# A change to a kernel

A Trainium2 kernel in raw Bass. Each change is traced through the code before it is run; then its result is given, and at the end why.

## The inputs

From the reference program:

~~~python
kernel_name = 'mk_audio_tower_d4_tok_audfeat256_r4_ff6eda'
~~~

The reference program's inputs, by name, type and shape:

~~~text
x: float32 [4, 750, 64]
L0_tok_w_real: float32 [64, 64, 16]
L0_tok_w_imag: float32 [64, 64, 16]
L0_tok_phases: float32 [16]
L0_attn_f_in_w: float32 [256, 64]
L0_attn_f_conv_w: float32 [128, 4]
L0_attn_f_conv_b: float32 [128]
L0_attn_f_xproj_w: float32 [36, 128]
L0_attn_f_dt_w: float32 [128, 4]
L0_attn_f_dt_b: float32 [128]
L0_attn_f_A_log: float32 [128, 16]
L0_attn_f_D: float32 [128]
L0_attn_f_out_w: float32 [64, 128]
L0_attn_b_in_w: float32 [256, 64]
L0_attn_b_conv_w: float32 [128, 4]
L0_attn_b_conv_b: float32 [128]
L0_attn_b_xproj_w: float32 [36, 128]
L0_attn_b_dt_w: float32 [128, 4]
L0_attn_b_dt_b: float32 [128]
L0_attn_b_A_log: float32 [128, 16]
L0_attn_b_D: float32 [128]
L0_attn_b_out_w: float32 [64, 128]
L0_ffn_Wq_pk: float32 [64, 512]
L0_ffn_pk_keys: float32 [2, 64, 8, 32]
L0_ffn_Wq: float32 [64, 512]
L0_ffn_keys_table: float32 [32768, 64]
L0_ffn_values_table: float32 [32768, 64]
L0_ffn_Wo: float32 [512, 64]
L1_attn_A: float32 [64]
L1_attn_B: float32 [64, 64]
L1_attn_C: float32 [64, 64]
L1_attn_h0: float32 [64]
L1_ffn_gamma: float32 [64]
L1_ffn_beta: float32 [64]
L1_ffn_Wr: float32 [64, 8]
L1_ffn_br: float32 [8]
L1_ffn_W1: float32 [8, 64, 128]
L1_ffn_b1: float32 [8, 128]
L1_ffn_W2: float32 [8, 128, 64]
L1_ffn_b2: float32 [8, 64]
L2_attn_wq: float32 [1024, 64]
L2_attn_wkv: float32 [128, 64]
L2_attn_wo: float32 [64, 1024]
L2_attn_q_norm_w: float32 [64]
L2_attn_k_norm_w: float32 [64]
L2_ffn_gate_w: float32 [64, 8]
L2_ffn_gate_b: float32 [8]
L2_ffn_w1: float32 [8, 64, 256]
L2_ffn_b1: float32 [8, 256]
L2_ffn_w2: float32 [8, 256, 64]
L2_ffn_b2: float32 [8, 64]
L3_attn_Wqk: float32 [128, 64]
L3_attn_Wv: float32 [64, 64]
L3_attn_Wpos: float32 [8, 3]
L3_attn_bpos: float32 [8]
L3_attn_Wproj: float32 [64, 64]
L3_attn_bproj: float32 [64]
L3_attn_gating: float32 [8]
L3_ffn_gate_w: float32 [64, 8]
L3_ffn_gate_b: float32 [8]
L3_ffn_W1: float32 [8, 64, 128]
L3_ffn_b1: float32 [8, 128]
L3_ffn_W2: float32 [8, 128, 64]
L3_ffn_b2: float32 [8, 64]
~~~

## The kernel

This version passes the check below. Parts that the changes do not touch are left out, as marked.

~~~python
import numpy as np
import concourse.bass as bass
from concourse import mybir
from concourse.alu_op_type import AluOpType as ALU
ACT = mybir.ActivationFunctionType
AX = mybir.AxisListType
F32 = mybir.dt.float32
BF16 = mybir.dt.bfloat16
U32 = mybir.dt.uint32
I32 = mybir.dt.int32
P = 128
B = 4
S_IN = 750
TAPS = 16
T = S_IN - TAPS + 1
NT = -(-T // P)
TP = NT * P
TAIL = T - (NT - 1) * P
TW = 736
D = 64
XC = TP + TAPS + 1
# ... lines 22 to 24 left out
DI, DS, DTR, DC = 128, 16, 4, 4
PH, NK, DK, TOPK = 8, 64, 32, 16
NKV = NK * NK
ROW = [TOPK // (a + 1) for a in range(TOPK)]
START = [sum(ROW[:a]) for a in range(TOPK)]
NCAND = sum(ROW)
GROUPS = [(a, ROW.count(ROW[a]), ROW[a]) for a in range(TOPK) if a == 0 or ROW[a] != ROW[a - 1]]
E = 8
CAP = -(-5 * B * T // (4 * E))
# ... lines 34 to 45 stand in the diff
    w |= {"pk_wq": (D, PH * D), "pk_wo": (P, 4 * D)}
    w |= {"ssm_A": (D, 1), "ssm_h0": (D, 1), "ssm_B": (D, D), "ssm_C": (D, D)}
    w |= {"gamma": (P, D), "beta": (P, D)}
    for m, f in (("m1", 128), ("m2", 256), ("m3", 128)):
        w |= {m + "_g": (D + 1, E), m + "_w1": (D, E * f), m + "_b1": (P, E * f // P), m + "_w2": (P, E * f // P * D),
# ... lines 51 to 57 stand in the diff
    return {"cv_r": (P, TAPS // 2 * D), "cv_i": (P, TAPS // 2 * D), "cv_ph": (P, TAPS // 2),
            "pk_q": (DK, 2 * PH * D), "pk_k": (DK, 2 * PH * NK)}
def columns(layout):
    at, place = 0, {}
    for name, (rows, cols) in layout.items():
        place[name] = (rows, at, cols)
        at += cols
    return place, at
class Core:
    def __init__(self, nc):
# ... lines 68 to 70 left out
        self.ps = nc.alloc_psum_tensor("psum", [P, 8, 512], F32)
        self.kept = {}
        self.last = None
        def sb(name, shape, dt=F32):
            return nc.alloc_sbuf_tensor(name, shape, dt)
# ... lines 76 to 88 left out
        self.yT = sb("normed_T", [D + 1, TP])
# ... lines 90 to 93 left out
        self.arena = sb("arena", [P, ARENA])
        self.at = 0
        self.kv = sb("gathered", [P, NT, 2, PH * D])
        self.poso = self.kv[:, :, :, :].rearrange("p t s n -> p (t s n)")[:, 0:B * NT * D].rearrange(
            "p (b t d) -> p b t d", b=B, t=NT)
        self.pv = sb("product_values", [P, NT, PH * D])
        n = NT * PH * TOPK
        self.idx, self.idx_next = sb("rows", [P, n], I32), sb("rows_next", [P, 2, n], I32)
        self.wgt, self.wgt_next = sb("row_weights", [P, n]), sb("row_weights_next", [P, 2, n])
        self.fetch = Fetch(self)
    def W(self, name):
        rows, at, cols = self.place[name]
        return self.w[0:rows, at:at + cols]
    def take(self, cols, rows=P, dt=F32):
        at = self.at
        self.at += cols
        assert self.at <= ARENA, (self.at, ARENA)
        v = self.arena[0:rows, at:at + cols]
        return v if dt == F32 else v.bitcast(dt)
    def free(self, at=0):
        self.at = at
    def sems(self, stage, names):
        if stage not in self.kept:
            self.kept[stage] = [self.nc.alloc_semaphore(f"{stage}_{n}") for n in names]
        return self.kept[stage]
# ... lines 119 to 125 left out
HALF = TOPK // 2
SLOTS = 4
LEAD = 2
class Fetch:
    def __init__(self, c):
        self.c = c
        self.rows = [c.nc.alloc_sbuf_tensor(f"fetched_{s}", [P, HALF, 2 * D], F32) for s in range(SLOTS)]
        self.part = c.nc.alloc_sbuf_tensor("fetched_sum", [P, 2 * D], F32)
        self.landed = [c.nc.alloc_semaphore(f"rows_landed_{s}") for s in range(SLOTS)]
        self.used, self.chain = c.nc.alloc_semaphore("rows_used"), c.nc.alloc_semaphore("rows_chain")
# ... lines 136 to 142 left out
    def limit(self):
        return min(self.total, self.eaten + LEAD) * HALF if self.active else 0
    def issue(self, pool, upto, most=1 << 30):
        c = self.c
        while self.active and self.started < upto and most:
            f, k = divmod(self.started, HALF)
            s = f % SLOTS
            if f >= SLOTS and k == 0:
                pool.wait_ge(self.used, f - SLOTS + 1)
            n = f // 2 * TOPK + f % 2 * HALF + k
            pool.indirect_dma_start(self.rows[s][:, k, :], None, self.table,
                                    bass.IndirectOffsetOnAxis(ap=c.idx[:, n:n + 1], axis=0)).then_inc(self.landed[s], 16)
            self.started += 1
            most -= 1
# ... lines 157 to 163 left out
    def link(self, dve, ins):
        self.links += 1
        ins.then_inc(self.chain, 1)
        dve.wait_ge(self.chain, self.links)
    def eat(self, dve):
# ... lines 169 to 177 left out
        nc.vector.tensor_reduce(part if f % 2 else o, rs, AX.X, ALU.add).then_inc(self.used, 1)
# ... lines 179 to 182 left out
    def finish(self):
# ... lines 184 to 186 left out
            def _(dve):
                while self.eaten < self.total:
                    self.eat(dve)
            @block.gpsimd
            def _(pool):
                c.clear(pool, c.last)
                self.issue(pool, self.total * HALF)
                for s in range(SLOTS):
                    pool.wait_ge(self.landed[s], 16 * HALF * (self.total // SLOTS))
        with c.nc.Block() as block:
            @block.gpsimd
            def _(pool):
                pool.dma_reset(range(self.landed[0].num, self.landed[-1].num + 1))
                pool.sem_clear(range(self.landed[0].num, self.chain.num + 1))
        c.last = None
        self.active = False
def linker(eng, sem, start=0):
    n = [start]
    def link(ins):
        n[0] += 1
        ins.then_inc(sem, 1)
        eng.wait_ge(sem, n[0])
    return link
def bc(ap, shape, axis):
    return ap.unsqueeze(axis).to_broadcast(shape)
def setup(c, weights, raw):
# ... lines 213 to 216 left out
    def R(name):
        rows, at, cols = place[name]
# ... lines 219 to 221 left out
    loaded, chain, trig, folded, anz, gz = c.sems("setup", ["loaded", "chain", "trig", "folded", "A", "gate"])
    with nc.Block() as block:
        @block.sync
        def _(sp):
            sp.dma_start(rw[:, :], raw).then_inc(loaded, 16)
            sp.dma_start(c.w[:, :], weights).then_inc(loaded, 16)
        @block.scalar
        def _(act):
            act.wait_ge(loaded, 32)
            for k, d in enumerate("fb"):
                act.activation(c.An[:, k, :], c.W(d + "_alog"), ACT.Exp).then_inc(anz, 1)
            act.activation(c.sg[:, :], c.W("ga_g"), ACT.Sigmoid).then_inc(gz, 1)
            act.wait_ge(trig, 1)
            act.activation(tr[2], tr[0], ACT.Sin, scale=TWO_PI).then_inc(trig, 1)
            act.activation(tr[3], tr[1], ACT.Sin, scale=TWO_PI).then_inc(trig, 1)
# ... lines 237 to 248 left out
            link(nc.vector.tensor_copy(c.bselb[:, :], c.W("bsel")))
# ... lines 250 to 268 left out
        def _(pe):
            pe.wait_ge(loaded, 32)
            for n in range(2 * PH):
                last = pe.matmul(c.ps[0:D, n // PH, n % PH * NK:(n % PH + 1) * NK], R("pk_q")[:, n * D:(n + 1) * D],
                                 R("pk_k")[:, n * NK:(n + 1) * NK], start=True, stop=True)
            last.then_inc(folded, 1)
    c.last = "setup"
TWO_PI = 6.283185307179586
ROUND = 12582912.0
def conv(c, x, b):
# ... lines 279 to 281 left out
    loaded, made = c.sems("conv", ["loaded", "made"])
    with nc.Block() as block:
        @block.sync
        def _(sp):
            sp.dma_start(xT[:, 0:XC - 1], x[bass.ds(b * P, P), :]).then_inc(loaded, 16)
        @block.tensor
        def _(pe):
            pe.wait_ge(loaded, 16)
            for i in range(NT):
                for m in range(TAPS // 2):
                    last = pe.matmul(c.ps[:, 0, i * D:(i + 1) * D], xT[:, i * P + 2 * m:(i + 1) * P + 2 * m],
                                     c.convw[:, m, :], start=(m == 0), stop=(m == TAPS // 2 - 1))
            last.then_inc(made, 1)
        @block.vector
        def _(dve):
            c.fetch.hook(dve, 8)
            c.fetch.hook(dve, 8)
            dve.wait_ge(made, 1)
            nc.vector.tensor_copy(c.h[:, :, :].rearrange("p t d -> p (t d)"), c.ps[:, 0, 0:NT * D])
        @block.gpsimd
        def _(pool):
            c.clear(pool, c.last)
            c.fetch.issue(pool, c.fetch.limit())
    c.last = "conv"
def norm(c, src, affine=None, stage="ln"):
    nc = c.nc
    chain, var, root, normed, turned = c.sems(stage, ["chain", "var", "root", "normed", "turned"])
# ... lines 309 to 311 left out
    with nc.Block() as block:
        @block.vector
        def _(dve):
# ... lines 315 to 320 left out
            nc.vector.tensor_scalar(v, s, 1.0 / D, LN_EPS, ALU.mult, ALU.add).then_inc(var, 1)
            dve.wait_ge(root, 1)
            link(nc.vector.reciprocal(r, std))
            if affine:
                link(nc.vector.tensor_tensor(c.y[:, :, :], c.y[:, :, :], bc(r, full, 2), ALU.mult))
                link(nc.vector.tensor_tensor(c.y[:, :, :], c.y[:, :, :], bc(affine[0], full, 1), ALU.mult))
                nc.vector.tensor_tensor(c.y[:, :, :], c.y[:, :, :], bc(affine[1], full, 1), ALU.add).then_inc(normed, 1)
# ... lines 328 to 331 left out
        def _(pe):
            pe.wait_ge(normed, 1)
            for i in range(NT):
                last = pe.transpose(c.ps[0:D, i // 4, i % 4 * P:(i % 4 + 1) * P], c.y[:, i, :], c.W("ident"))
                if i in (3, NT - 1):
                    last.then_inc(turned, 1)
        @block.scalar
        def _(act):
            act.wait_ge(var, 1)
            nc.scalar.activation(std, v, ACT.Sqrt).then_inc(root, 1)
            for k, (lo, hi) in enumerate(((0, 4), (4, NT))):
                act.wait_ge(turned, k + 1)
                nc.scalar.activation(c.yT[0:D, lo * P:hi * P], c.ps[0:D, k, 0:(hi - lo) * P], ACT.Copy)
        @block.gpsimd
        def _(pool):
            c.clear(pool, c.last)
            c.fetch.issue(pool, c.fetch.limit())
    c.last = stage
def mamba(c):
# ... lines 351 to 354 left out
    xc, sz, dt, dtx = (c.take(TW) for _ in range(4))
    bcb = c.take(TW // 2, 96, BF16)
    dA = [c.take(TW) for _ in range(2)]
    dBu = [c.take(TW) for _ in range(2)]
# ... lines 359 to 365 left out
    (chain, padded, projected, evacuated, convolved, activated, low, lowcopied, dtproj, soft, dtready,
     split, bready, cready, decay, inp, state, outp, summed, gated, aready, prod) = c.sems("mamba", [
# ... lines 368 to 370 left out
    def two(bank, rows=P):
        return c.ps[0:rows, bank:bank + 2, 0:H]
    def halves(v, rows=P):
        return v.rearrange("p (s n) -> p s n", s=2)
    sums = []
    with nc.Block() as block:
        @block.tensor
        def _(pe):
            for k, d in enumerate("fb"):
                if k:
                    pe.wait_ge(outp, DS)
# ... lines 382 to 414 left out
            pe.wait_ge(outp, 2 * DS)
# ... lines 416 to 421 left out
        def _(act):
            for k, d in enumerate("fb"):
# ... lines 424 to 427 left out
                nc.scalar.activation(halves(xin[:, DC - 1:]), two(0), ACT.Copy).then_inc(evacuated, 1)
                act.wait_ge(projected, 2 * k + 2)
                nc.scalar.activation(halves(sz), two(2), ACT.Silu).then_inc(activated, 1)
                act.wait_ge(convolved, 3 * k + 3)
                nc.scalar.activation(xc, v, ACT.Silu, bias=c.W(d + "_cb")).then_inc(activated, 1)
                act.wait_ge(low, k + 1)
                nc.scalar.activation(halves(dlow), two(4, DTR), ACT.Copy).then_inc(lowcopied, 1)
                act.wait_ge(dtproj, k + 1)
                nc.scalar.activation(halves(ea), two(0), ACT.Abs, bias=c.W(d + "_dtb")).then_inc(aready, 1)
                nc.scalar.activation(halves(eb), two(0), ACT.Relu, bias=c.W(d + "_dtb")).then_inc(soft, 1)
                act.wait_ge(aready, 3 * k + 1)
                nc.scalar.activation(ec, ea, ACT.Exp, scale=-1.0).then_inc(aready, 1)
                act.wait_ge(aready, 3 * k + 2)
                nc.scalar.activation(ed, ec, ACT.Ln, bias=1.0).then_inc(aready, 1)
                act.wait_ge(dtready, k + 1)
                for n in range(DS):
# ... lines 444 to 446 left out
                    nc.scalar.activation(dA[g % 2], dt, ACT.Exp, scale=c.An[:, k, n:n + 1]).then_inc(decay, 1)
        @block.vector
        def _(dve):
            link = linker(dve, chain)
            for k, d in enumerate("fb"):
# ... lines 452 to 459 left out
                for j in range(DC - 1):
                    nc.vector.scalar_tensor_tensor(out=v, in0=xin[:, j:j + TW], scalar=cw[:, j:j + 1], in1=v,
                                                   op0=ALU.mult, op1=ALU.add).then_inc(convolved, 1)
                    dve.wait_ge(convolved, 3 * k + j + 1)
                dve.wait_ge(low, k + 1)
                if k:
                    dve.wait_ge(cready, DS)
                link(nc.vector.tensor_copy(halves(bcb[0:32, :]), two(6, 32)))
                link(nc.vector.tensor_tensor(halves(r1), two(6, 32), halves(bcb[0:32, :]), ALU.subtract))
                link(nc.vector.tensor_copy(mid, r1))
                link(nc.vector.tensor_tensor(r2, r1, mid, ALU.subtract))
                link(nc.vector.tensor_copy(bcb[32:64, :], mid))
                nc.vector.tensor_copy(bcb[64:96, :], r2).then_inc(split, 1)
                dve.wait_ge(aready, 3 * k + 3)
                dve.wait_ge(soft, k + 1)
# ... lines 475 to 488 stand in the diff
                        dve.wait_ge(summed, (g - 2) // DS * (DS + 1) + (g - 2) % DS + 2)
                    nc.vector.tensor_tensor(halves(hc[g % 2]), halves(hs[g % 2]), two(o + 2), ALU.mult).then_inc(outp, 1)
                    sums.append((c.fetch.eaten * HALF, c.fetch.limit()))
                    c.fetch.hook(dve, 1.7)
            dve.wait_ge(prod, 1)
            hf = c.h[:, :, :].rearrange("p t d -> p (t d)")
            link(nc.vector.tensor_tensor(hf, hf, c.ps[:, 0, 0:NT * D], ALU.add))
            link(nc.vector.tensor_tensor(c.h[:, :, :], c.h[:, :, :], c.y[:, :, :], ALU.add))
        @block.gpsimd
        def _(pool):
            c.clear(pool, c.last)
            nc.gpsimd.memset(xin[:, 0:DC - 1], 0.0).then_inc(padded, 1)
            for k in range(2):
                nc.gpsimd.memset(yd[k][:, TW:TP], 0.0).then_inc(padded, 1)
            for k, d in enumerate("fb"):
# ... lines 504 to 506 left out
                for n in range(DS):
# ... lines 508 to 510 left out
                    pool.wait_ge(summed, k * (DS + 1) + n + 1)
                    nc.gpsimd.tensor_tensor(yacc, yacc, hc[g % 2], ALU.add).then_inc(summed, 1)
                    c.fetch.issue(pool, sums[g][1], most=2)
                pool.wait_ge(summed, (k + 1) * (DS + 1))
                nc.gpsimd.tensor_tensor(yd[k][:, 0:TW], yacc, sz, ALU.mult).then_inc(gated, 1)
            c.fetch.issue(pool, c.fetch.limit())
    c.last = "mamba"
def topk(c, b):
# ... lines 519 to 522 left out
    rest = c.take(2 * PH * NK).rearrange("p (s h k) -> p s h k", s=2, h=PH)
# ... lines 524 to 530 left out
    pos = c.take(PH * TOPK, dt=U32).rearrange("p (h k) -> p h k", h=PH)
# ... lines 532 to 536 left out
    chain, scored, copied, taken, shift, expd = c.sems("topk", ["chain", "scored", "copied", "taken", "shift", "exp"])
    def largest(dve, link, lists):
        for src, _, top, _ in lists:
# ... lines 540 to 542 left out
        for src, left, top, _ in lists:
# ... lines 544 to 546 left out
        for _, left, top, _ in lists:
# ... lines 548 to 555 left out
    with nc.Block() as block:
        @block.tensor
        def _(pe):
            for i in range(NT):
                if i >= 2:
                    pe.wait_ge(copied, i - 1)
                for s in range(2):
                    last = pe.matmul(c.ps[:, i % 2 * 2 + s, :], c.yT[0:D, i * P:(i + 1) * P],
                                     c.fold[:, s, :, :].rearrange("p h k -> p (h k)"), start=True, stop=True)
                last.then_inc(scored, 1)
        @block.scalar
        def _(act):
            for i in range(NT):
                act.wait_ge(scored, i + 1)
                if i >= 2:
                    act.wait_ge(taken, i - 1)
                nc.scalar.activation(sim[i % 2].rearrange("p (s n) -> p s n", s=2),
                                     c.ps[:, i % 2 * 2:i % 2 * 2 + 2, :], ACT.Copy).then_inc(copied, 1)
# ... lines 574 to 579 left out
        def _(dve):
            link = linker(dve, chain)
            nc.vector.tensor_copy(c.hall[:, one(b), :], c.h[:, :, :].rearrange("p t d -> p (t d)").unsqueeze(1))
            for i in range(NT):
                dve.wait_ge(copied, i + 1)
# ... lines 585 to 603 left out
                nc.vector.tensor_tensor(shifted, best, best[:, :, 0:1].to_broadcast([P, PH, TOPK]),
                                        ALU.subtract).then_inc(shift, 1)
# ... lines 606 to 623 left out
        def _(pool):
            c.clear(pool, c.last)
            c.fetch.issue(pool, c.fetch.limit())
    c.last = "topk"
def pk_project(c, kv, q, kT):
    nc = c.nc
    made, copied = c.sems("pkp", ["made", "copied"])
    n_units = 2 * (PH // 2) + 2 * (PH // 2)
    with nc.Block() as block:
        @block.tensor
        def _(pe):
            u = 0
            for hp in range(PH // 2):
                for s in range(2):
                    if u >= 4:
                        pe.wait_ge(copied, u - 3)
                    pe.matmul(c.ps[:, u % 4, 0:TP // 2], c.W("pk_wq")[:, hp * P:(hp + 1) * P],
                              c.yT[0:D, s * TP // 2:(s + 1) * TP // 2], start=True, stop=True).then_inc(made, 1)
                    u += 1
            for hp in range(PH // 2):
                for s in range(2):
                    pe.wait_ge(copied, u - 3)
# ... lines 646 to 648 left out
                    last.then_inc(made, 1)
                    u += 1
        @block.scalar
        def _(act):
            for u in range(n_units):
                act.wait_ge(made, u + 1)
                hp, s = u % 8 // 2, u % 2
                dst = (q[:, s * NT // 2:(s + 1) * NT // 2, hp, :] if u < 8 else
                       kT[:, hp, s * TP // 2:(s + 1) * TP // 2].rearrange("p (t n) -> p t n", n=P))
                nc.scalar.activation(dst, c.ps[:, u % 4, 0:TP // 2].rearrange("p (t n) -> p t n", n=P), ACT.Copy,
                                     scale=(float(D) ** -0.5 if u < 8 else 1.0)).then_inc(copied, 1)
        @block.vector
        def _(dve):
            nc.vector.tensor_copy(c.pv[:, :, :], c.kv[:, :, 1, :])
        @block.gpsimd
        def _(pool):
            c.clear(pool, c.last)
            c.fetch.issue(pool, c.fetch.limit())
    c.last = "pkp"
def attention(c, heads, span, q, k, v, dv, out, masks=None, rowscale=None, finish=None, pos=None):
    nc = c.nc
    at = c.at
    wide = max(min(span(j)[1] * P, T) - span(j)[0] * P for j in range(NT))
    wide = -(-wide // P) * P
    units = [(j, h) for j in range(NT) for h in range(heads)]
# ... lines 674 to 678 left out
    lin = [c.take(wide) for _ in range(2)] if pos else None
# ... lines 680 to 682 left out
    chain, scored, biased, expd, tready, copy_a, copy_v, summed, normed, linear, lift, back = c.sems(
# ... lines 684 to 691 left out
    def cols(j):
        t0, t1 = span(j)
        return min(t1 * P, T) - t0 * P
# ... lines 695 to 706 left out
    def rows(t):
        return min(P, T - t * P)
    with nc.Block() as block:
        @block.tensor
        def _(pe):
            def scores(u):
# ... lines 713 to 727 left out
                last.then_inc(scored, 1)
# ... lines 729 to 770 left out
        def copy(eng, n):
# ... lines 772 to 775 left out
            parts = [(a, b, P)] if rows(b - 1) == P else [(a, b - 1, P), (b - 1, b, rows(b - 1))]
            ins = None
            for x, y, r in parts:
# ... lines 779 to 781 left out
                if n % 2 == 0:
                    ins = nc.scalar.activation(dst, src, ACT.Copy)
                else:
                    ins = nc.vector.tensor_copy(dst, src)
            ins.then_inc((copy_a, copy_v)[n % 2], 1)
        @block.scalar
        def _(act):
            def lift_sums(j):
                act.wait_ge(summed, of[(j + 1) * heads - 1][-1] + 1)
# ... lines 791 to 803 stand in the diff
                nc.scalar.activation(probs[u % 2][:, 0:w], sc[u % 2][:, 0:w] if pos else S(u, w), ACT.Exp,
                                     bias=nb[:, u:u + 1], scale=rowscale(h, j) if rowscale else 1.0,
                                     accum_out=zs[:, u:u + 1]).then_inc(expd, 1)
                if u:
                    for n in of[u - 1]:
                        if n % 2 == 0:
# ... lines 810 to 817 left out
        def _(dve):
# ... lines 819 to 829 left out
            for u, (j, h) in enumerate(units):
                w = cols(j)
                if pos:
                    dve.wait_ge(linear, u + 1)
                    if u >= 2:
                        dve.wait_ge(expd, u - 1)
                    nc.vector.scalar_tensor_tensor(out=sc[u % 2][:, 0:w], in0=pos.dist2(j), scalar=pos.w2(h),
                                                   in1=lin[u % 2][:, 0:w], op0=ALU.mult, op1=ALU.add).then_inc(scored, 1)
                dve.wait_ge(scored, u + 1)
# ... lines 839 to 842 left out
                else:
                    nc.vector.tensor_reduce(nb[:, u:u + 1], src, AX.X, ALU.max, negate=True).then_inc(biased, 1)
# ... lines 845 to 856 left out
        def _(pool):
            c.clear(pool, c.last)
            c.fetch.issue(pool, c.fetch.limit())
    c.last = "attention"
    c.free(at)
def project(c, src, weight, chunks, bias=None):
    nc = c.nc
    at = c.at
    width = src.shape[2] // chunks
    turned = [c.take(4 * P) for _ in range(2)]
    chain, tready, copied, done = c.sems("project", ["chain", "turned", "copied", "done"])
# ... lines 868 to 871 left out
    with nc.Block() as block:
        @block.tensor
        def _(pe):
            def product(n):
                i, a, b = groups[n]
                pe.wait_ge(copied, n + 1)
# ... lines 878 to 881 left out
            for n, (i, a, b) in enumerate(groups):
                if n >= 2:
                    pe.wait_ge(copied, n - 1)
# ... lines 885 to 892 left out
        def _(act):
            for n, (i, a, b) in enumerate(groups):
                act.wait_ge(tready, n + 1)
                if n >= 2:
                    act.wait_ge(done, n - 1)
                nc.scalar.activation(turned[n % 2][0:width, 0:(b - a) * P], c.ps[0:width, n % 2, 0:(b - a) * P],
                                     ACT.Copy).then_inc(copied, 1)
        @block.vector
        def _(dve):
            link = linker(dve, chain)
            if bias is not None:
                link(nc.vector.tensor_tensor(c.h[:, :, :], c.h[:, :, :], bc(bias, [P, NT, D], 1), ALU.add))
            for _ in groups:
                c.fetch.hook(dve, 1.6)
            dve.wait_ge(done, len(groups))
            hf = c.h[:, :, :].rearrange("p t d -> p (t d)")
            nc.vector.tensor_tensor(hf, hf, c.ps[:, 7, 0:NT * D], ALU.add)
        @block.gpsimd
        def _(pool):
            c.clear(pool, c.last)
            c.fetch.issue(pool, c.fetch.limit())
    c.last = "project"
    c.free(at)
def ssm(c):
# ... lines 917 to 919 left out
    made, ran, out, zero = c.sems("ssm", ["made", "ran", "out", "zero"])
    with nc.Block() as block:
        @block.tensor
        def _(pe):
            for s in range(2):
                last = pe.matmul(c.ps[0:D, s, 0:TW // 2], c.W("ssm_B"), c.yT[0:D, s * (TW // 2):(s + 1) * (TW // 2)],
                                 start=True, stop=True)
            last.then_inc(made, 1)
            pe.wait_ge(ran, 2)
            pe.wait_ge(zero, 1)
            for i in range(NT):
                last = pe.matmul(c.ps[:, 2, i * D:(i + 1) * D], st[:, i * P:(i + 1) * P], c.W("ssm_C"),
                                 start=True, stop=True)
            last.then_inc(out, 1)
        @block.vector
        def _(dve):
            dve.wait_ge(made, 1)
            a = c.W("ssm_A").to_broadcast([D, TW // 2])
            nc.vector.tensor_tensor_scan(st[:, 0:TW // 2], a, c.ps[0:D, 0, 0:TW // 2], c.W("ssm_h0"), ALU.mult,
                                         ALU.add).then_inc(ran, 1)
            dve.wait_ge(ran, 1)
            nc.vector.tensor_tensor_scan(st[:, TW // 2:TW], a, c.ps[0:D, 1, 0:TW // 2],
                                         st[:, TW // 2 - 1:TW // 2], ALU.mult, ALU.add).then_inc(ran, 1)
            dve.wait_ge(out, 1)
            hf = c.h[:, :, :].rearrange("p t d -> p (t d)")
            nc.vector.tensor_tensor(hf, hf, c.ps[:, 2, 0:NT * D], ALU.add)
        @block.gpsimd
        def _(pool):
            c.clear(pool, c.last)
            nc.gpsimd.memset(st[:, TW:TP], 0.0).then_inc(zero, 1)
            c.fetch.issue(pool, c.fetch.limit())
    c.last = "ssm"
def experts(c, m, kind, func, nf):
    nc = c.nc
    c.free()
    HB = TP // 2
# ... lines 956 to 966 left out
    chain, gated, h1, act_done, downed, yused, sh, exd, hot, counted = c.sems(
# ... lines 968 to 971 left out
    with nc.Block() as block:
# ... lines 973 to 1010 left out
        def _(act):
# ... lines 1012 to 1016 left out
            for n, (e, f) in enumerate(steps):
# ... lines 1018 to 1021 left out
                nc.scalar.activation(hid[n % 3].rearrange("p (s n) -> p s n", s=2),
                                     c.ps[:, n % 2 * 2:n % 2 * 2 + 2, 0:HB], func, bias=b1).then_inc(act_done, 1)
        @block.vector
        def _(dve):
# ... lines 1026 to 1031 left out
            else:
                link(nc.vector.tensor_reduce(s1, lg, AX.X, ALU.max))
                nc.vector.tensor_tensor(t8, lg, bc(s1, full8, 2), ALU.subtract).then_inc(sh, 1)
# ... lines 1035 to 1047 left out
            if kind == "capacity":
                nc.vector.tensor_tensor(eq0, eq0, bc(c.W("valid"), full8, 2), ALU.mult).then_inc(hot, 1)
# ... lines 1050 to 1062 left out
            else:
                link(nc.vector.tensor_tensor(eq1, iota, bc(topf[:, :, 1], full8, 2), ALU.is_equal))
                if kind == "top2_logits":
                    nc.vector.tensor_tensor(s1, top[:, :, 1], top[:, :, 0], ALU.subtract).then_inc(sh, 1)
# ... lines 1067 to 1070 left out
                    w0, w1 = s4, s3
                else:
                    w0, w1 = top[:, :, 0], top[:, :, 1]
# ... lines 1074 to 1100 left out
        def _(pool):
            c.clear(pool, c.last)
            c.fetch.issue(pool, c.fetch.limit())
    c.last = m
def rotary(c, q, kT, v, rs):
    nc = c.nc
    at = c.at
    HB = TP // 2
# ... lines 1109 to 1111 left out
    chain, made, prod, rot, sqd, vready, normq, root, summed = c.sems(
        "rotary", ["chain", "made", "products", "rotated", "squared", "v", "square_sums", "root", "means"])
    units = [(hp, s) for hp in range(QH // 2 + 1) for s in range(2)]
    NQ = QH // 2
    def halves(v):
        return v.rearrange("p (t n) -> p t n", n=P)
# ... lines 1118 to 1120 left out
    with nc.Block() as block:
        @block.tensor
        def _(pe):
# ... lines 1124 to 1138 left out
            for u, (hp, s) in enumerate(units):
# ... lines 1140 to 1145 left out
                pe.matmul(c.ps[:, 2 * (u % 3) + 1, 0:HB], ws, x, start=True, stop=True).then_inc(made, 1)
                if u >= 2 and units[u - 2][0] < NQ:
                    squares(u - 2)
            pe.wait_ge(prod, 2 * len(units))
# ... lines 1150 to 1165 left out
        def _(dve):
            link = linker(dve, chain)
            for u, (hp, s) in enumerate(units):
                dve.wait_ge(made, u + 1)
                nc.vector.tensor_tensor(dst(hp, s), halves(c.ps[:, 2 * (u % 3), 0:HB]),
                                        halves(c.W("cos")[:, s * HB:(s + 1) * HB]), ALU.mult).then_inc(prod, 1)
                nc.vector.tensor_tensor(tmp[u % 2], halves(c.ps[:, 2 * (u % 3) + 1, 0:HB]),
                                        halves(c.W("sin")[:, s * HB:(s + 1) * HB]), ALU.mult).then_inc(prod, 1)
                dve.wait_ge(prod, 2 * u + 2)
                nc.vector.tensor_tensor(dst(hp, s), dst(hp, s), tmp[u % 2], ALU.add).then_inc(rot, 1)
                c.fetch.hook(dve, 4.0)
            dve.wait_ge(normq, len(units))
            nc.vector.tensor_scalar(ssq, c.ps[:, 6, 0:NT * QH], 1.0 / D, RMS_EPS, ALU.mult, ALU.add).then_inc(summed, 1)
            nc.vector.tensor_scalar(rk.rearrange("p (s n) -> p s n", s=2), c.ps[:, 0:2, 0:HB], 1.0 / D, RMS_EPS,
                                    ALU.mult, ALU.add).then_inc(summed, 1)
# ... lines 1181 to 1186 left out
        def _(pool):
            c.clear(pool, c.last)
            c.fetch.issue(pool, c.fetch.limit())
            c.fetch.issue(pool, c.fetch.limit())
    c.last = "rotary"
    c.free(at)
def gated_value(c, b):
    nc = c.nc
    (made,) = c.sems("gv", ["made"])
    with nc.Block() as block:
        @block.tensor
        def _(pe):
            for i in range(NT):
                last = pe.matmul(c.ps[:, 0, i * D:(i + 1) * D], c.yT[0:D, i * P:(i + 1) * P], c.W("ga_v"),
                                 start=True, stop=True)
            last.then_inc(made, 1)
        @block.vector
        def _(dve):
            nc.vector.tensor_copy(c.hall[:, one(b), :], c.h[:, :, :].rearrange("p t d -> p (t d)").unsqueeze(1))
            dve.wait_ge(made, 1)
            nc.vector.tensor_copy(c.vall[:, :, :, one(b), :].rearrange("p t h b d -> p (t h) (b d)"),
                                  c.ps[:, 0, 0:NT * D].rearrange("p (n d) -> p n d", d=GD))
        @block.gpsimd
        def _(pool):
            c.clear(pool, c.last)
            c.fetch.issue(pool, c.fetch.limit())
    c.last = "gv"
class Distances:
    def __init__(self, c, dist, dist2, bias):
        self.c, self.t, self.t2, self.bias = c, dist, dist2, bias
    def dist(self, j):
        return self.t[:, DOFF - j * P:DOFF - j * P + T]
    def dist2(self, j):
        return self.t2[:, DOFF - j * P:DOFF - j * P + T]
    def w0(self, h):
        return self.c.W("ga_wpos")[:, 3 * h:3 * h + 1]
    def w2(self, h):
        return self.c.W("ga_wpos")[:, 3 * h + 2:3 * h + 3]
    def b(self, h):
        return self.bias[:, h:h + 1]
# ... lines 1227 to 1232 stand in the diff
        @block.sync
        def _(sp):
            sp.dma_start(t, dist).then_inc(loaded, 16)
# ... lines 1236 to 1241 stand in the diff
            link(nc.vector.scalar_tensor_tensor(out=bias, in0=w[:, :, 1], scalar=0.0, in1=c.W("ga_bpos"),
                                                op0=ALU.mult, op1=ALU.add))
        @block.gpsimd
        def _(pool):
            c.clear(pool, c.last)
            c.fetch.issue(pool, c.fetch.limit())
    c.last = "dist"
    def finish(j, z, rz, o, link):
        link(nc.vector.tensor_tensor(a, rz, c.sg[:, :], ALU.mult))
        link(nc.vector.tensor_tensor(c.poss[:, j, :], a, z, ALU.mult))
        shape = [P, GH, B, GD]
        return nc.vector.tensor_tensor(c.poso[:, :, j, :].rearrange("p b (h d) -> p h b d", h=GH),
                                       o.rearrange("p (h b d) -> p h b d", h=GH, b=B),
                                       a.unsqueeze(2).unsqueeze(3).to_broadcast(shape), ALU.mult)
    attention(c, GH, lambda j: (0, NT), None, None,
              lambda h, t: c.vall[0:min(P, T - t * P), t, h, :, :].rearrange("p b d -> p (b d)"), B * GD, None,
              finish=finish, pos=Distances(c, t, t2, bias))
def gated_load(c, b, pcur, v, also_clear):
    nc = c.nc
    with nc.Block() as block:
        @block.vector
        def _(dve):
            nc.vector.tensor_copy(c.h[:, :, :].rearrange("p t d -> p (t d)").unsqueeze(1), c.hall[:, one(b), :])
            nc.vector.tensor_copy(pcur.rearrange("p t d -> p (t d)"),
                                  c.poso[:, one(b), :, :].rearrange("p b t d -> p (b t d)"))
            nc.vector.memset(v, 0.0)
        @block.gpsimd
        def _(pool):
            c.clear(pool, c.last, *also_clear)
            c.fetch.issue(pool, c.fetch.limit())
# ... lines 1272 to 1307 stand in the diff
    full = (NT - 1) * P
    with nc.Block() as block:
        @block.sync
        def _(sp):
            o = out[one(b), 0:full, :].rearrange("b (t p) d -> p (b t) d", p=P)
            sp.dma_start(o, c.h[:, 0:NT - 1, :]).then_inc(stored, 16)
            sp.dma_start(out[one(b), full:T, :].rearrange("b p d -> (b p) d"), c.h[0:TAIL, NT - 1, :]).then_inc(stored, 16)
            sp.wait_ge(stored, 32)
        @block.gpsimd
        def _(pool):
            c.clear(pool, c.last)
            c.fetch.issue(pool, c.fetch.limit())
    c.last = "store"
def swap(c, rows=None, load=None):
# ... lines 1322 to 1324 left out
        def _(dve):
            if load is not None:
                nc.vector.tensor_copy(c.h[:, :, :].rearrange("p t d -> p (t d)").unsqueeze(1), c.hall[:, one(load), :])
            if rows is not None:
                nc.vector.tensor_copy(c.idx[:, :].unsqueeze(1), c.idx_next[:, one(rows), :])
                nc.vector.tensor_copy(c.wgt[:, :].unsqueeze(1), c.wgt_next[:, one(rows), :])
        @block.gpsimd
        def _(pool):
            c.clear(pool, c.last)
    c.last = None
# ... lines 1335 to 1340 left out
def back(c, b, fetch=None):
# ... lines 1342 to 1381 left out
def audio_tower(nc, x, weights, raw, dist, table, out, stop=99, dump=None):
# ... lines 1383 to 1386 left out
    swap(c, rows=0)
# ... lines 1388 to 1391 left out
    swap(c, rows=1, load=0)
    back(c, 0, fetch=lambda: gather(8.6))
    front(c, x, 3)
    c.fetch.finish()
    with nc.Fori(2, B) as b:
        swap(c, rows=b - 2, load=b - 1)
        back(c, b - 1, fetch=lambda: gather(6.6))
        c.fetch.finish()
    swap(c, load=B - 1)
    back(c, B - 1)
# ... lines 1402 to 1409 stand in the diff
        part, wsum, rsum = c.take(GH), c.take(GH), c.take(GH)
        at = c.at
        c.sems("store", ["stored"])
        gated_load(c, b, pcur, v, ("store",))
        norm(c, c.h[:, :, :])
        gated_project(c, q, k, v)
        def finish(j, z, rz, sums, link):
            shape = [P, GH, GD]
            oj = o[:, j, :].rearrange("p (h d) -> p h d", h=GH)
            link(nc.vector.tensor_tensor(part, rz, c.omg[:, :], ALU.mult))
            link(nc.vector.tensor_tensor(wsum, part, z, ALU.mult))
            link(nc.vector.tensor_tensor(wsum, wsum, c.poss[:, j, :], ALU.add))
            link(nc.vector.reciprocal(rsum, wsum))
# ... lines 1423 to 1432 stand in the diff
        experts(c, "m3", "top2_probs", ACT.Gelu, 1)
        store(c, out, b)
def shape_constants():
    p = np.arange(P)
    big = np.float32(-1e30)
    q, k = p[:, None], p[None, :]
    freqs = np.float32(10000.0) ** (np.float32(-2.0) * np.arange(D // 2, dtype=np.float32) / np.float32(D))
    theta = np.arange(TP, dtype=np.float32)[None, :] * freqs.astype(np.float32)[:, None]
    cos, sin = np.cos(theta), np.sin(theta)
    sgn = np.stack([-sin, sin], axis=1).reshape(D, TP)
    valid = np.ones((P, NT), np.float32)
    valid[TAIL:, NT - 1] = 0
    bsel = np.concatenate([np.eye(32, dtype=np.float32)] * 3)
    return {
        "ident": np.eye(P), "cos": np.tile(np.repeat(cos, 2, axis=0), (2, 1)), "sin": np.tile(sgn, (2, 1)),
        "masks": np.concatenate([np.where(k < q, big, 0), np.where(k > q, big, 0)], axis=1),
# ... lines 1449 to 1455 stand in the diff
    a = np.zeros((P, total), np.float32)
    for name, (rows, at, cols) in place.items():
        a[0:rows, at:at + cols] = np.asarray(parts[name], np.float32).reshape(rows, cols)
    return a
def lay_out(n):
    w = shape_constants()
    col = lambda a: np.asarray(a).reshape(-1, 1)
    wide = lambda a: np.broadcast_to(np.asarray(a).reshape(1, -1), (P, np.asarray(a).size))
    for d in "fb":
        g = lambda s: np.asarray(n[f"L0_attn_{d}_{s}"])
# ... lines 1466 to 1475 left out
    for m, pre, names in (("m1", "L1_ffn_", ("Wr", "br", "W1", "b1", "W2", "b2")),
                          ("m2", "L2_ffn_", ("gate_w", "gate_b", "w1", "b1", "w2", "b2")),
                          ("m3", "L3_ffn_", ("gate_w", "gate_b", "W1", "b1", "W2", "b2"))):
        gw, gb, w1, b1, w2, b2 = (np.asarray(n[pre + s]) for s in names)
        f = w1.shape[2]
        w |= {m + "_g": np.concatenate([gw, gb[None]]), m + "_w1": w1.transpose(1, 0, 2),
              m + "_b1": b1.reshape(E, f // P, P).transpose(2, 1, 0),
              m + "_w2": w2.reshape(E, f // P, P, D).transpose(2, 1, 0, 3), m + "_b2": b2.reshape(1, -1)}
    wq, wkv, wo = (np.asarray(n["L2_attn_" + s]) for s in ("wq", "wkv", "wo"))
    swap = lambda a: a.reshape(-1, 2, D)[:, ::-1].reshape(-1, D)
    twice = lambda a: np.concatenate([a, a])
    wk, wv = wkv[:D], wkv[D:]
    w |= {"wa_q": wq.T, "wa_qs": swap(wq).T, "wa_k": twice(wk).T, "wa_ks": twice(swap(wk)).T, "wa_v": wv.T,
# ... lines 1489 to 1499 stand in the diff
    ph = np.asarray(n["L0_tok_phases"]).reshape(TAPS // 2, 2)
    pq = np.asarray(n["L0_ffn_Wq_pk"]).reshape(D, 2 * PH, DK).transpose(2, 1, 0)
    pk = np.asarray(n["L0_ffn_pk_keys"]).transpose(3, 0, 2, 1)
    raw = {"cv_r": taps(n["L0_tok_w_real"]), "cv_i": taps(n["L0_tok_w_imag"]), "cv_ph": np.repeat(ph.T, D, axis=0),
           "pk_q": pq, "pk_k": pk}
    x = np.asarray(n["x"])
    xp = np.zeros((B, 2, D, XC - 1), np.float32)
    xp[:, 0, :, :S_IN] = x.transpose(0, 2, 1)
    xp[:, 1, :, :S_IN - 1] = x.transpose(0, 2, 1)[:, :, 1:]
    dist = (np.arange(DCOLS)[None, :] - DOFF - np.arange(P)[:, None]).astype(np.float32)
    table = np.concatenate([np.asarray(n["L0_ffn_keys_table"]), np.asarray(n["L0_ffn_values_table"])], axis=1)
    return {"x": xp.reshape(B * P, XC - 1), "weights": packed(weight_layout(), w), "raw": packed(setup_layout(), raw),
            "dist": dist, "table": table}
# ... lines 1513 to 1522 left out
~~~

## The check

Each version is built for the chip and then run in the instruction-level simulator with its race detector on. The run must end, and the outputs must be finite and agree with the reference within bounds. A version can fail by a data race, a semaphore race, a deadlock, NaN or inf, wrong values, a read of memory that it has not written, or a refusal by the build. The simulator fills memory that was never written with NaN and refuses most reads of bytes that still belong to an earlier tile.

## Change 1, to the kernel above

~~~diff
--- before.py
+++ after.py
@@ -34,12 +34,14 @@
 QH, WINDOW = 16, 128
 RMS_EPS = 1.1920929e-07
 GH, GD = 8, 8
+SPLIT = 3
+GK = SPLIT * 32
 DOFF = (NT - 1) * P
 DCOLS = DOFF + T
 def weight_layout():
     w = {"ident": (P, P), "cos": (P, TP), "sin": (P, TP), "masks": (P, 2 * P), "blockones": (P, P),
          "ones": (P, P), "tri": (P, P), "iota": (P, 64), "headoff": (P, PH * TOPK), "valid": (P, NT),
-         "bsel": (96, 32)}
+         "bsel": (96, 32), "parts": (P, SPLIT)}
     for d in "fb":
         w |= {d + "_in": (D, 2 * DI), d + "_cw": (DI, DC), d + "_cb": (DI, 1), d + "_xp": (DI, DTR + 2 * DS),
               d + "_dtw": (DTR, DI), d + "_dtb": (DI, 1), d + "_alog": (DI, DS), d + "_D": (DI, 1), d + "_out": (DI, D)}
@@ -51,7 +53,7 @@
               m + "_b2": (1, E * D)}
     w |= {"wa_q": (D, QH * D), "wa_qs": (D, QH * D), "wa_k": (D, P), "wa_ks": (D, P), "wa_v": (D, D),
           "wa_qn": (P, 1), "wa_kn": (P, 1), "wa_o": (P, QH * D * D // P)}
-    w |= {"ga_q": (D, 2 * P), "ga_k": (D, 2 * P), "ga_v": (D, D), "ga_wpos": (P, GH * 3), "ga_bpos": (P, GH),
+    w |= {"ga_q": (D, D), "ga_k": (D, D), "ga_v": (D, D), "ga_wpos": (P, GH * 3), "ga_bpos": (P, GH),
           "ga_g": (P, GH), "ga_o": (D, D), "ga_ob": (P, D)}
     return w
 def setup_layout():
@@ -475,14 +477,18 @@
                 nc.vector.tensor_tensor(dt, eb, ed, ALU.add).then_inc(dtready, 1)
                 dve.wait_ge(dtready, k + 1)
                 link(nc.vector.tensor_tensor(dtx, dt, xc, ALU.mult))
+                def state_input(g):
+                    dve.wait_ge(bready, g + 1)
+                    nc.vector.tensor_tensor(halves(dBu[g % 2]), halves(dtx), two(4 * (g % 2)), ALU.mult).then_inc(inp, 1)
+                state_input(k * DS)
                 for n in range(DS):
                     g = k * DS + n
                     o = 4 * (g % 2)
-                    dve.wait_ge(bready, g + 1)
-                    nc.vector.tensor_tensor(halves(dBu[g % 2]), halves(dtx), two(o), ALU.mult).then_inc(inp, 1)
                     dve.wait_ge(decay, g + 1)
                     dve.wait_ge(inp, g + 1)
                     nc.vector.tensor_tensor_scan(hs[g % 2], dA[g % 2], dBu[g % 2], 0.0, ALU.mult, ALU.add).then_inc(state, 1)
+                    if n + 1 < DS:
+                        state_input(g + 1)
                     dve.wait_ge(cready, g + 1)
                     dve.wait_ge(state, g + 1)
                     if g >= 2:
@@ -791,13 +797,18 @@
                 if j:
                     act.wait_ge(back, j)
                 nc.scalar.activation(lifted, O(j), ACT.Copy).then_inc(lift, 1)
+            def line(u):
+                j, h = units[u]
+                if u >= 2:
+                    act.wait_ge(scored, u - 1)
+                nc.scalar.activation(lin[u % 2][:, 0:cols(j)], pos.dist(j), ACT.Identity, scale=pos.w0(h),
+                                     bias=pos.b(h)).then_inc(linear, 1)
+            if pos:
+                line(0)
             for u, (j, h) in enumerate(units):
                 w = cols(j)
-                if pos:
-                    if u >= 2:
-                        act.wait_ge(scored, u - 1)
-                    nc.scalar.activation(lin[u % 2][:, 0:w], pos.dist(j), ACT.Identity, scale=pos.w0(h),
-                                         bias=pos.b(h)).then_inc(linear, 1)
+                if pos and u + 1 < len(units):
+                    line(u + 1)
                 act.wait_ge(biased, u + 1)
                 if u >= 2:
                     act.wait_ge(tready, of[u - 2][-1] + 1)
@@ -1227,6 +1238,8 @@
 def positional(c, dist):
     nc = c.nc
     c.free()
+    c.repeated = [c.fetch.rows[s][0:D, :, :].rearrange("p k n -> p (k n)")[:, 0:GH * GK].rearrange(
+        "p (h r) -> p h r", h=GH) for s in range(2)]
     t, t2, bias, a = c.take(DCOLS), c.take(DCOLS), c.take(GH), c.take(GH)
     loaded, chain = c.sems("dist", ["loaded", "chain"])
     with nc.Block() as block:
@@ -1236,6 +1249,10 @@
         @block.vector
         def _(dve):
             link = linker(dve, chain)
+            for s in range(2):
+                w = c.W("ga_k" if s else "ga_q").rearrange("p (h d) -> p h d", d=GD)
+                for n in range(GK // GD):
+                    nc.vector.tensor_copy(c.repeated[s][:, :, n * GD:(n + 1) * GD], w)
             dve.wait_ge(loaded, 16)
             link(nc.vector.tensor_tensor(t2, t, t, ALU.mult))
             w = c.W("ga_wpos").rearrange("p (h k) -> p h k", k=3)
@@ -1272,36 +1289,87 @@
     c.last = None
 def gated_project(c, q, k, v):
     nc = c.nc
-    made, copied = c.sems("gp", ["made", "copied"])
+    at = c.at
+    made, first, rest, second, whole, chain = c.sems("gp", ["made", "first", "rest", "second", "whole", "chain"])
     HB = TP // 2
+    r = [c.take(TP, GK) for _ in range(2)]
+    a1, a2 = ([c.take(TP // 2, GK, BF16) for _ in range(2)] for _ in range(2))
+    a3 = c.take(TP // 2, GK, BF16)
+    units = [(h, s) for h in range(GH) for s in range(2)]
+    scale = (float(GD) ** -0.5, 1.0)
+    mask = [c.W("parts")[0:GK, m:m + 1] for m in range(SPLIT)]
+    def X(u):
+        return c.ps[0:GK, u % 3 * 2:u % 3 * 2 + 2, 0:HB]
+    def halves(x):
+        return x.rearrange("p (s n) -> p s n", s=2)
+    def one_part(u):
+        h, s = units[u]
+        return q[:, h, :] if s == 0 else a1[u // 2 % 2]
     with nc.Block() as block:
         @block.tensor
         def _(pe):
-            for u in range(8):
-                g, s = u // 2 % 2, u % 2
-                if u >= 4:
-                    pe.wait_ge(copied, u - 3)
-                pe.matmul(c.ps[:, u % 4, 0:HB], c.W("ga_q" if u < 4 else "ga_k")[:, g * P:(g + 1) * P],
-                          c.yT[0:D, s * HB:(s + 1) * HB], start=True, stop=True).then_inc(made, 1)
             for i in range(NT):
-                last = pe.matmul(c.ps[:, 4, i * D:(i + 1) * D], c.yT[0:D, i * P:(i + 1) * P], c.W("ga_v"),
+                last = pe.matmul(c.ps[:, 6, i * D:(i + 1) * D], c.yT[0:D, i * P:(i + 1) * P], c.W("ga_v"),
                                  start=True, stop=True)
             last.then_inc(made, 1)
+            for u, (h, s) in enumerate(units):
+                if u >= 3:
+                    pe.wait_ge(rest, u - 2)
+                w = c.repeated[s][:, h, :]
+                for n in range(2):
+                    last = pe.matmul(X(u)[:, n, :], w, c.yT[0:D, n * HB:(n + 1) * HB], start=True, stop=True)
+                last.then_inc(made, 1)
         @block.scalar
         def _(act):
-            for u in range(8):
-                g, s = u // 2 % 2, u % 2
-                act.wait_ge(made, u + 1)
-                nc.scalar.activation((q if u < 4 else k)[:, g, s * HB:(s + 1) * HB], c.ps[:, u % 4, 0:HB], ACT.Copy,
-                                     scale=(float(GD) ** -0.5 if u < 4 else 1.0)).then_inc(copied, 1)
-            act.wait_ge(made, 9)
+            def parts(u):
+                h, s = units[u]
+                act.wait_ge(rest, u + 1)
+                if u >= 2:
+                    act.wait_ge(whole, u - 1)
+                if s == 0:
+                    nc.scalar.activation(q[32:64, h, :], r[u % 2][32:64, :], ACT.Copy)
+                else:
+                    nc.scalar.activation(k[:, h, :], a1[u // 2 % 2], ACT.Copy, scale=mask[0])
+                nc.scalar.activation(a2[u % 2], r[u % 2], ACT.Copy).then_inc(second, 1)
+            act.wait_ge(made, 1)
             nc.scalar.activation(v.rearrange("p t (h r) -> p (t h) r", r=32)[:, :, 0:GD],
-                                 c.ps[:, 4, 0:NT * D].rearrange("p (n d) -> p n d", d=GD), ACT.Copy)
+                                 c.ps[:, 6, 0:NT * D].rearrange("p (n d) -> p n d", d=GD), ACT.Copy)
+            for u, (h, s) in enumerate(units):
+                act.wait_ge(made, u + 2)
+                if s and u >= 4:
+                    act.wait_ge(whole, u - 3)
+                nc.scalar.activation(halves(one_part(u)), X(u), ACT.Copy, scale=scale[s]).then_inc(first, 1)
+                if u:
+                    parts(u - 1)
+            parts(len(units) - 1)
+        @block.vector
+        def _(dve):
+            link = linker(dve, chain)
+            def join(u):
+                h, s = units[u]
+                dve.wait_ge(second, u + 1)
+                if s == 0:
+                    nc.vector.tensor_tensor(q[64:96, h, :], r[u % 2][64:96, :], a2[u % 2][64:96, :],
+                                            ALU.subtract).then_inc(whole, 1)
+                else:
+                    kh = k[:, h, :]
+                    link(nc.vector.tensor_tensor(a3, r[u % 2], a2[u % 2], ALU.subtract))
+                    link(nc.vector.scalar_tensor_tensor(out=kh, in0=a2[u % 2], scalar=mask[1], in1=kh,
+                                                        op0=ALU.mult, op1=ALU.add))
+                    nc.vector.scalar_tensor_tensor(out=kh, in0=a3, scalar=mask[2], in1=kh,
+                                                   op0=ALU.mult, op1=ALU.add).then_inc(whole, 1)
+            for u, (h, s) in enumerate(units):
+                dve.wait_ge(first, u + 1)
+                nc.vector.scalar_tensor_tensor(out=halves(r[u % 2]), in0=X(u), scalar=scale[s],
+                                               in1=halves(one_part(u)), op0=ALU.mult, op1=ALU.subtract).then_inc(rest, 1)
+                if u:
+                    join(u - 1)
+            join(len(units) - 1)
         @block.gpsimd
         def _(pool):
             c.clear(pool, c.last)
-            c.fetch.issue(pool, c.fetch.limit())
     c.last = "gp"
+    c.free(at)
 def store(c, out, b):
     nc = c.nc
     (stored,) = c.sems("store", ["stored"])
@@ -1402,8 +1470,10 @@
     positional(c, dist)
     with nc.Fori(0, B) as b:
         c.free()
-        q = c.take(2 * TP).rearrange("p (g n) -> p g n", g=2)
-        k = c.take(2 * TP).rearrange("p (g n) -> p g n", g=2)
+        halfway = B * NT * D
+        q, k = (a[0:GK, at:at + GH * TP // 2].bitcast(BF16).rearrange("p (h n) -> p h n", h=GH) for a, at in (
+            (c.pv[:, :, :].rearrange("p t n -> p (t n)"), 0),
+            (c.kv[:, :, :, :].rearrange("p t s n -> p (t s n)"), halfway)))
         v = c.take(NT * GH * 32).rearrange("p (t n) -> p t n", t=NT)
         o = c.take(NT * D).rearrange("p (t d) -> p t d", d=D)
         pcur = c.take(NT * D).rearrange("p (t d) -> p t d", d=D)
@@ -1423,10 +1493,9 @@
             link(nc.vector.tensor_tensor(oj, sums.rearrange("p (h r) -> p h r", h=GH)[:, :, 0:GD], bc(part, shape, 2), ALU.mult))
             link(nc.vector.tensor_tensor(o[:, j, :], o[:, j, :], pcur[:, j, :], ALU.add))
             return nc.vector.tensor_tensor(oj, oj, bc(rsum, shape, 2), ALU.mult)
-        rows = lambda h: slice(h % 4 * 32, h % 4 * 32 + GD)
         attention(c, GH, lambda j: (0, NT),
-                  lambda h, j: q[rows(h), h // 4, j * P:(j + 1) * P],
-                  lambda h, lo, hi: k[rows(h), h // 4, lo:hi],
+                  lambda h, j: q[:, h, j * P:(j + 1) * P],
+                  lambda h, lo, hi: k[:, h, lo:hi],
                   lambda h, t: v[0:min(P, T - t * P), t, h * 32:(h + 1) * 32], 32, o, finish=finish)
         project(c, o, lambda m: c.W("ga_o"), 1, bias=c.W("ga_ob"))
         norm(c, c.h[:, :, :])
@@ -1449,7 +1518,7 @@
         "blockones": (q // D == k // D), "ones": np.ones((P, P)), "tri": (q <= k),
         "iota": np.broadcast_to(np.arange(64), (P, 64)),
         "headoff": np.broadcast_to(np.repeat(np.arange(PH) * NKV, TOPK), (P, PH * TOPK)),
-        "valid": valid, "bsel": bsel,
+        "valid": valid, "bsel": bsel, "parts": (p[:, None] % 32 // GD == np.arange(SPLIT)),
     }
 def packed(layout, parts):
     place, total = columns(layout)
@@ -1489,11 +1558,7 @@
           "wa_qn": col(twice(np.asarray(n["L2_attn_q_norm_w"]))), "wa_kn": col(twice(np.asarray(n["L2_attn_k_norm_w"]))),
           "wa_o": rows128(wo.T)}
     wqk = np.asarray(n["L3_attn_Wqk"])
-    def spread(a):
-        o = np.zeros((GH, 32, D), np.float32)
-        o[:, :GD] = a.reshape(GH, GD, D)
-        return o.reshape(2 * P, D).T
-    w |= {"ga_q": spread(wqk[:D]), "ga_k": spread(wqk[D:]), "ga_v": np.asarray(n["L3_attn_Wv"]).T,
+    w |= {"ga_q": wqk[:D].T, "ga_k": wqk[D:].T, "ga_v": np.asarray(n["L3_attn_Wv"]).T,
           "ga_wpos": wide(n["L3_attn_Wpos"]), "ga_bpos": wide(n["L3_attn_bpos"]), "ga_g": wide(n["L3_attn_gating"]),
           "ga_o": np.asarray(n["L3_attn_Wproj"]).T, "ga_ob": wide(n["L3_attn_bproj"])}
     taps = lambda a: np.asarray(a).reshape(D, D, TAPS // 2, 2).transpose(3, 1, 2, 0)
~~~

### Trace

1. The diff, hunk by hunk.
   - Constants: SPLIT = 3, GK = 96; a weight "parts" (128, 3); `ga_q`/`ga_k` shrink from 256 to 64 columns.
   - `mamba`: `state_input(g+1)` moves ahead of the output multiply of g; dBu, banks 0-1/4-5, sems bready, inp.
   - `attention`: the `lin` line of u+1 is issued before the Exp of u; sems scored, linear.
   - `positional`: `c.repeated` is laid over `c.fetch.rows[0..1]`, filled by 24 copies per operand's two passes in all.
   - `gated_project`: rewritten; banks 0-5 and 6, r, a1, a2, a3, six semaphores; its fetch issue goes.
   - `audio_tower`: q and k become bf16 [96, 8, 768] inside `c.pv` and `c.kv`; the row lambda goes.
   - Host: "parts" data, and plain transposes for ga_q/ga_k.

2. Can the early `state_input` overwrite a dBu still being read, or stall? At g=0: input 0, scan 0 (inp is 1), then input 1 writes dBu[1] after bready 2. At g=5, input 6 writes dBu[0], last read by scan 4, for which `dve.wait_ge(state, g + 1)` at g=4 already waited. At g=15, `n + 1 < DS` stops it; g=16 starts from `state_input(k * DS)`, after the new dtx is linked. Each scan g still sees inp reach exactly g+1. The producer of bready is left out. Its B banks alternate, and at this point outputs 0..g-1 have been issued, which is what reuse of the two-deep banks needs. Within one `k`, no printed line makes B of g+1 depend on output g. Nothing fails on the printed lines.

3. Does `line(u+1)` overwrite a live `lin`? `line(0)` and `line(1)` need no wait. `line(2)`, issued at u=1, waits scored 1: the vector STT of unit 0, reader of lin[0], is done. A middle trip, `line(7)` at u=6, waits scored 6, so STT 0..5 are done, and 5 used lin[1]. STT 5 needs linear 6 and expd 4, both issued earlier by the scalar engine, so no cycle. The last trip is guarded by `u + 1 < len(units)`. Closed.

4. Does `c.repeated` fit, and is the storage idle? Each fetched slot is 8 × 128 = 1024 columns; 8 × 96 = 768 are used on rows 0-63. The loop ends with `c.fetch.finish()`, which waits for all landed rows and sets `active = False`; later `back` carries no fetch, and `issue` does nothing when inactive. That also makes the removed issue harmless. The copies cover n = 0..11, thus all 96 columns for each head, and are read only in later blocks. Source columns are h*8+d, as the new `wqk[:D].T` gives.

5. Are q and k inside their hosts? pv holds 6 × 512 = 3072 columns; q needs 8 × 384 = 3072, exact. kv holds 6144; poso takes 0..1535, k takes 1536..4607. So `pcur` read from poso in every iteration is intact. pv and kv values belong to the first layer's product keys, finished by then. Arena use: r 1536, a1 and a2 1536, a3 384, on v 1536, o and pcur 768 and 24 for sums: 5784. The printed takes of `mamba` alone reach 4·736 + 368 + 4·736 = 6256, so it fits ARENA. Weight columns shrink.

6. PSUM rotation in `gated_project`. v goes to bank 6, six slices of 64; made 1 releases its scalar read. Unit u uses banks 2(u%3) and the next: u=0 0-1, u=1 2-3, u=2 4-5, u=3 0-1 again after rest 1. rest 1 is on the vector read of X(0), and that read waited first 1, the scalar read. For u=15, rest 13 covers unit 12. The scalar read of X(u) and the vector read of X(u) are ordered by first. Reads of units fewer than three apart lie in different banks, and those three apart are ordered by the wait on rest, so the collision rule of the Trainium skill's "PSUM — Partial Sum Buffer" is kept. Each matmul is 384 fp32, inside one bank.

7. The SBUF buffers there.
   - r[u%2]: before rest(u) the vector queue has run join(u-2), which waited second u-1, so the scalar read of r is complete; join's own read is earlier on the same in-order queue.
   - a2[u%2]: `act.wait_ge(whole, u - 1)` covers join(u-2).
   - a1: u=5 waits whole 2, which covers unit 1, the prior user of a1[0]; u=7 waits 4, covering unit 3.
   - k[:, h]: its scalar write has no increment; the following a2 activation increments second. Is the earlier write complete? The Trainium skill's "PSUM — Partial Sum Buffer" calls the scalar queue strict FIFO, and `copy` in `attention` likewise increments only on its last piece. The two writes retire in that queue's order, so second covers both.
   - q rows 32-63 are rewritten only after rest(u); rows 64-95 after second.
   - a3 and the in-place kh are separated by `link`.

8. Is there a cycle? Scalar: first 0, first 1, parts 0 (rest 1), first 2, parts 1 (rest 2), first 3, parts 2 (rest 3, whole 1). Vector: rest 0, rest 1, join 0 (second 1), rest 2, join 1. whole 1 comes from join 0, which needs only parts 0. Last: parts 15 needs whole 14, join 13, issued in vector trip 14. No cycle. Counts: made reaches 17 and first waits u+2, maximum 17. The chain reaches 16 in each iteration and the stage is cleared by the next one through `c.last = "gp"`.

9. Arithmetic. q rows 0-31 hold q1 = bf16(scale·X), rows 32-63 hold bf16(r), rows 64-95 hold r − a2. k rows by `p % 32 // 8`: group 0 k1, 1 k2, 2 k3, 3 zero. Contraction over 96 rows gives (q1+q2+q3)·(k1+k2+k3), each pair once. The row copies are identical because the weight is repeated 12 times, and the remainder is formed from the same fp32 product. Group 3 is finite times zero. Precision stays close to fp32.

10. Operand legality. STT takes one PSUM input and one SBUF input; slices start at 0, 32 or 64, and both SBUF inputs share a start quadrant, as "VectorE: DVE Perf Modes" in the Trainium skill asks. Masks are [96, 1] from partition 0. `ACT.Copy` with a pointer scale is new in print; the engine's scale may be per-partition, though the builder's handling for Copy is not printed. Both score operands are bf16; the hidden score lines take whatever the lambdas return.

11. Weighing. No step found a missing wait, overlap or wrong index. The riskiest new access is the vector read of k[:, h] written by an unsignalled activation, closed by `act`'s in-order queue and `second`. The residual doubt lies in builder rules for Copy with a pointer scale and in hidden score lines. The forecast is a pass.

Verdict before the run: it passes the check (chance of passing: 86 in 100).

### Result

The version failed with a data race.

~~~text
RaceCondition: Single-core race (core 0)
WRITE(arena) without proper synchronization with prior op READ(arena) which is DVE instruction #7707, but this WRITE is only synchronized with DVE instructions through #7705.
Prior Instruction I-34422 : DVE TensorTensor wait:S[gp_second]>=1 out=[dt.bfloat16@product_values_set+393216:[[6144, 32], [1, 768]]] in=[dt.float32@arena_set+784664:[[12224, 32], [1, 768]], dt.bfloat16@arena_set+1573936:[[24448, 32], [1, 768]]] op=AluOpType.subtract  update:S[gp_whole]++1
Current Instruction I-34424 : DVE TensorScalarPtr wait:S[gp_first]>=3 out=[dt.float32@arena_set+2328:[[12224, 96], [1, 768]]] in=[dt.float32@psum_set+2048:[[4096, 96], [512, 2], [1, 384]], 0.3535533905932738, dt.bfloat16@product_values_set+768:[[6144, 96], [1, 768]]] op0=AluOpType.mult reverse0=False op1=AluOpType.subtract reverse1=False apply_transpose=False is_tensor_scalar_addr=False is_scalar_tensor_tensor=True is_tensor_tensor_scan=False negate_second_output=False  update:S[gp_rest]++1
~~~

## Trying a fix

The fault is the claim on `r` in step 7. The prior operation, I-34422 (DVE #7707), is `join(0)`: it reads `r[0][64:96, :]`, waits `gp_second` 1 and increments `gp_whole`. The current one, I-34424, waits `gp_first` 3, so it is the `rest` instruction of unit 2, overwriting all 96 rows of `r[0]` while its synchronization with DVE reaches only #7705. The step took queue order as completion, and `join(0)`'s read is signalled only by `whole`, on which the vector engine never waits.

~~~diff
--- before.py
+++ after.py
@@ -1361,4 +1361,6 @@
             for u, (h, s) in enumerate(units):
                 dve.wait_ge(first, u + 1)
+                if u >= 2:
+                    dve.wait_ge(whole, u - 1)
                 nc.vector.scalar_tensor_tensor(out=halves(r[u % 2]), in0=X(u), scalar=scale[s],
                                                in1=halves(one_part(u)), op0=ALU.mult, op1=ALU.subtract).then_inc(rest, 1)
~~~

Before unit u overwrites `r[u % 2]`, `whole` at u - 1 shows `join(u - 2)` finished. That join was issued in trip u - 1 and needs only `second` u - 1, so no cycle appears; the last wait is 14 at u = 15. The `a3` reuse is covered too. The remaining risk is a later fault that this one hid: the pointer scale in `ACT.Copy`, or the left-out score lines of `attention` with 96-row bf16 operands. A pass is likely. Chance of passing: 85 in 100.

The patched version passed the check.

The pass confirms the cause: with `dve.wait_ge(whole, u - 1)`, `rest` of unit u follows completion of `join(u - 2)`; the patched version was not run on a chip. This removes the reported race and keeps the change. At odd units the wait orders more than `r` needs, since `link` already waits for the read. No other printed place needs the mend.

## Why change 1 failed

The rule, shown by the message, is that program order on DVE does not order a write after an earlier DVE read; a wait or an explicit drain must. The kernel before the change had no vector instructions in `gated_project`, so the case did not arise there.

On a chip the Trainium skill's "VectorE: DVE Perf Modes" settles it by its model of held instructions: join(0) outputs from partition 64 and rest(2) from partition 0, so rest(2) is held until join(0) finishes. By that model only the checker objects; not run.

The trace in hindsight. Step 7 closed `r` with "join's own read is earlier on the same in-order queue". It traced the scalar read of `r` through `second` but looked for no wait on the vector read. The printed code showed the gap: in the failing version only the scalar engine waits on `whole`, in `parts` and before odd `first` activations, and not far enough forward to cover `rest` of an even unit. Writing out rest(0), rest(1), join(0), rest(2) with their waits would have shown it.

Step 11 named the unsignalled scalar write of `k[:, h, :]` as the riskiest new access. The patched version leaves that write unsignalled and passes the check, so the risk lay elsewhere.

To carry over. When a rotating buffer is refilled by the engine that also read it last, find the wait or the drain that covers that last read, and do not accept the queue's order in its place. Check each parity of the rotation separately, since here only the odd units had a `link` after the read.
